# A change to a kernel

A Trainium2 kernel in raw Bass. Each change is traced through the code before it is run; then its result is given, and at the end why.

## The inputs

From the reference program:

~~~python
kernel_name = 'mk_seq_postln_d1_jaxref_r4_667b9b'
~~~

The reference program's inputs, by name, type and shape:

~~~text
L0_attn_hidden_states: float32 [4, 2048, 256]
L0_attn_Wq: float32 [256, 256]
L0_attn_Wk: float32 [256, 256]
L0_attn_Wv: float32 [256, 256]
L0_attn_Wb: float32 [4, 256]
L0_attn_conv_q: float32 [256, 4]
L0_attn_conv_k: float32 [256, 4]
L0_attn_conv_v: float32 [256, 4]
L0_attn_fir_s: float32 [4, 64, 3]
L0_attn_fir_m: float32 [4, 64, 15]
L0_attn_fir_l: float32 [4, 64, 63]
L0_attn_gate_w: float32 [4, 5, 256]
L0_attn_gate_b: float32 [4, 5]
L0_attn_log_temp: float32 [4, 1]
L0_attn_eps_param: float32 [4, 1]
L0_attn_norm_w: float32 [64]
L0_attn_Wo: float32 [256, 256]
L0_ffn_w1_w: float32 [1024, 256]
L0_ffn_w1_s: float32 [1024]
L0_ffn_w2_w: float32 [1024, 256]
L0_ffn_w2_s: float32 [1024]
L0_ffn_h1_w: float32 [1024, 1024]
L0_ffn_h1_s: float32 [1024]
L0_ffn_h2_w: float32 [1024, 1024]
L0_ffn_h2_s: float32 [1024]
L0_ffn_w3_w: float32 [256, 1024]
L0_ffn_w3_s: float32 [256]
~~~

## The kernel

This version passes the check below. Parts that the changes do not touch are left out, as marked.

~~~python
import concourse.bass as bass
from concourse import mybir
from contextlib import ExitStack
f32 = mybir.dt.float32
f32r = mybir.dt.float32r
i32 = mybir.dt.int32
ALU = mybir.AluOpType
ACT = mybir.ActivationFunctionType
AX = mybir.AxisListType
P = 128
BATCH, SEQ, D, HEADS = 4, 2048, 256, 4
DK = D // HEADS
KT = D // P
STEPS = SEQ // P
TOK = BATCH * P
CONV = 4
HALO = CONV - 1
XW = P + HALO
FIRS = (3, 15, 63)
NF = len(FIRS)
WIN = 64
FIRPAD = 3 * WIN
FCH = 8
CH = 32
NQ = P // CH
BH = BATCH * KT
NS = 2 * BH
GRP = STEPS * NS
SLOTS = GRP * NQ // P
# ... lines 30 to 39 stand in the diff
    def __init__(self, nc, sems):
        self.nc, self.ctx, self.sems = nc, ExitStack(), sems
    def sb(self, name, shape, dt=f32):
        return self.ctx.enter_context(self.nc.sbuf_tensor(name, shape, dt))
    def ps(self, name, shape):
        return self.ctx.enter_context(self.nc.psum_tensor(name, shape, f32))
    def sem(self, name):
        return self.sems.enter_context(self.nc.semaphore(name))
    def pair(self, name):
        return [self.sem(f"{name}{i}") for i in range(2)]
# ... lines 50 to 53 left out
    return bass.AP(tensor=ap.tensor, offset=ap.offset, ap=[*ap.ap, [0, n]])
def bcast_mid(ap, n):
    return bass.AP(tensor=ap.tensor, offset=ap.offset, ap=[ap.ap[0], [0, n], *ap.ap[1:]])
def project(nc, sems, io, keep):
    st = Stage(nc, sems)
    with st.ctx:
        w_qkv = st.sb("w_qkv", [P, KT, 3 * D])
        w_gate = st.sb("w_gate", [P, KT, NGATE + HEADS])
        taps = st.sb("taps", [P, 3 * KT, CONV])
        zero = st.sb("zero", [WIN, BATCH, D])
# ... lines 64 to 70 stand in the diff
        vrev = [st.sb(f"vrev{i}", [P, BATCH, D]) for i in range(2)]
# ... lines 72 to 79 stand in the diff
        zeroed = st.sem("p1_zeroed")
        zero_stored = st.sem("p1_zero_stored")
        xt_ready = st.pair("p1_xt_ready")
        proj_ready, tap_done = st.sem("p1_proj_ready"), st.sem("p1_tap_done")
        conv_step, conv_done, silu_done = st.sem("p1_conv_step"), st.sem("p1_conv_done"), st.sem("p1_silu_done")
        sq_done = st.sem("p1_sq_done")
        diag_ready, ktok_ready, vtok_ready, small_ready = (st.sem(f"p1_{n}_ready") for n in ("diag", "ktok", "vtok", "small"))
        diag_out, ktok_out, vtok_out, small_out = (st.sem(f"p1_{n}_out") for n in ("diag", "ktok", "vtok", "small"))
        qk_stored, k_stored, v_stored, r_stored = (st.pair(f"p1_{n}_stored") for n in ("qk", "k", "v", "r"))
        rev_done, vrev_ready, vrev_out = st.sem("p1_rev_done"), st.sem("p1_vrev_ready"), st.sem("p1_vrev_out")
        NL = 4
        CB = 3 * KT
        with nc.Block() as block:
            @block.sync
            def _(sp):
                sp.dma_start(const[:, :], io["const"]).then_inc(loaded, 16)
                sp.dma_start(w_qkv[:, :, :], io["w_qkv"]).then_inc(loaded, 16)
                sp.dma_start(w_gate[:, :, :], io["w_gate"]).then_inc(loaded, 16)
# ... lines 98 to 110 stand in the diff
                    sp.dma_start(io["vr_s"][:, bass.ds(t * -P + (SEQ - P), P), :].rearrange("b p d -> p b d"),
                                 vrev[p][:, :, :]).then_inc(r_stored[p], 16)
                load(0, 0)
                load(1, 1)
                sp.wait_ge(zeroed, 1)
# ... lines 116 to 126 stand in the diff
                    sp.wait_ge(v_stored[p], 8 * STEPS + 16)
                    sp.wait_ge(r_stored[p], 8 * STEPS + 16)
                sp.wait_ge(zero_stored, 16)
# ... lines 130 to 205 stand in the diff
                def silu(t, p, cb):
                    act.wait_ge(conv_done, t * CB + cb + 3)
                    nc.scalar.activation(yT[p][:, cb, :].rearrange("p (b n) -> p b n", b=BATCH),
                                         acc[cb % 3][:, :, :], ACT.Silu).then_inc(silu_done, 1)
# ... lines 210 to 306 stand in the diff
        prm = st.sb("prm", [P, NGATE + 2 * HEADS])
        itemp = st.sb("itemp", [P, HEADS])
        eps = st.sb("eps", [P, HEADS])
        slope = st.sb("slope", [P, HEADS])
        half = st.sb("half", [P, STEPS * BATCH, HEADS])
        lg = st.sb("lg", [P, STEPS * BATCH, HEADS, 5])
        mx = st.sb("mx", [P, STEPS * BATCH * HEADS])
        beta = st.sb("beta", [P, STEPS * BATCH, HEADS])
        ssk = st.sb("ssk", [P, STEPS * BATCH, HEADS])
        gam = st.sb("gam", [P, STEPS, 2, BH])
# ... lines 317 to 323 stand in the diff
        lgf = lg[:, :, :, :].rearrange("p t h f -> p (t h) f")
        blocks = gdiag[:, :, :].rearrange("p t (s j) -> p (t s) j", j=CH)
        def streams(ap):
            return ap.rearrange("p (t b) (k r) -> p t r (b k)", t=STEPS, r=2)
        prm_in, exps, roots = st.sem("p2_prm_in"), st.sem("p2_exps"), st.sem("p2_roots")
# ... lines 329 to 335 stand in the diff
                src = io["prm"]
                sp.dma_start(prm[:, :], bass.AP(tensor=src.tensor, offset=0, ap=[[0, P], [1, NGATE + 2 * HEADS]])).then_inc(prm_in, 16)
                sp.wait_ge(diag_scaled, 1)
                sp.dma_start(io["a_s"], blocks).then_inc(diag_stored, 16)
                sp.wait_ge(diag_stored, 16)
                for q in range(NQ):
                    for g in range(GRP // P):
                        sp.dma_start(tri[:, q * (GRP // P) + g, :, :],
                                     io["a_s"][q * CH:q * CH + CH, g * P:g * P + P, :].rearrange("i g j -> g i j")
                                     ).then_inc(tri_in, 16)
                sp.wait_ge(inv_done, GRP // P)
                for name, buf in (("t_s", inv), ("d_s", tri)):
                    if buf is tri:
                        sp.wait_ge(turned, 1)
                    for q in range(NQ):
                        for g in range(GRP // P):
                            sp.dma_start(io[name][q * CH:q * CH + CH, g * P:g * P + P, :].rearrange("j g i -> g j i"),
                                         buf[:, q * (GRP // P) + g, :, :]).then_inc(inv_stored, 16)
                sp.wait_ge(inv_stored, 16 * 2 * SLOTS)
            @block.scalar
            def _(act):
                act.wait_ge(prm_in, 16)
                nc.scalar.activation(itemp[:, :], prm[:, NGATE:NGATE + HEADS], ACT.Exp, scale=-1.0).then_inc(exps, 1)
                nc.scalar.activation(beta[:, :, :], raw[:, :, NGATE:NGATE + HEADS], ACT.Exp, scale=-1.0).then_inc(exps, 1)
                act.wait_ge(to_exp, 1)
                nc.scalar.activation(lgf, lgf, ACT.Exp).then_inc(exps, 1)
                act.wait_ge(to_root, 1)
                nc.scalar.activation(scales[:, 0, :, :].rearrange("p t (b h) -> p (t b) h", b=BATCH), ssk[:, :, :], ACT.Sqrt)
                nc.scalar.activation(rq[:, :, :], rq[:, :, :], ACT.Sqrt).then_inc(roots, 1)
                act.wait_ge(inv_done, GRP // P)
                nc.scalar.activation(tri[:, :, :, :], inv[:, :, :, :].rearrange("p s c i -> p s i c"), ACT.Copy).then_inc(turned, 1)
            @block.vector
            def _(dve):
                n = [0]
                def link(ins):
                    n[0] += 1
                    ins.then_inc(chain, 1)
# ... lines 373 to 379 stand in the diff
                dve.wait_ge(exps, 1)
                link(nc.vector.tensor_tensor(lg[:, :, :, :], lg[:, :, :, :],
                                             bcast(bcast_mid(itemp[:, :], NT), 5), ALU.mult))
                link(nc.vector.tensor_reduce(mx[:, :], lgf, AX.X, ALU.max))
                nc.vector.tensor_tensor(lgf, lgf, bcast(mx[:, :], 5), ALU.subtract).then_inc(to_exp, 1)
                link(nc.vector.tensor_scalar(eps[:, :], prm[:, NGATE + HEADS:NGATE + 2 * HEADS], 0.0, 0.2, ALU.max, ALU.min))
                link(nc.vector.tensor_scalar(slope[:, :], eps[:, :], -5.0, 1.0, ALU.mult, ALU.add))
                dve.wait_ge(exps, 2)
                link(nc.vector.tensor_scalar(beta[:, :, :], beta[:, :, :], 1.0, None, ALU.add))
# ... lines 389 to 401 left out
                nc.vector.tensor_tensor(blocks, blocks, bcast_mid(const[:, C_DIAG:C_DIAG + CH], GRP),
                                        ALU.mult).then_inc(diag_scaled, 1)
# ... lines 404 to 409 left out
                dve.wait_ge(tri_in, 16 * SLOTS)
                for i in range(1, CH):
                    pr = prod[:, 0:SLOTS * i * i].rearrange("p (s c j) -> p s c j", s=SLOTS, c=i)
                    a = tri[:, :, i, 0:i]
                    a = bass.AP(tensor=a.tensor, offset=a.offset, ap=[a.ap[0], a.ap[1], [0, i], a.ap[2]])
                    link(nc.vector.tensor_tensor(pr, inv[:, :, 0:i, 0:i], a, ALU.mult))
                    link(nc.vector.tensor_reduce(inv[:, :, 0:i, i:i + 1].rearrange("p s c o -> p s (c o)"), pr, AX.X, ALU.add))
                dve.wait_ge(gam_turned, 1)
                for g in range(GRP // P):
# ... lines 419 to 424 stand in the diff
                for g in range(GRP // P):
                    last = nc.tensor.transpose(gamT[:, g, :], gam[:, :, :, :].rearrange("p t r s -> p (t r s)")[:, g * P:g * P + P],
                                               const[:, C_ID:C_ID + P])
                last.then_inc(gam_turned, 1)
def fir(nc, sems, io, keep):
    st = Stage(nc, sems)
    with st.ctx:
        win = [st.sb(f"win{i}", [P, BATCH, 2 * STEPS, DK]) for i in range(2)]
        toe = [st.sb(f"toe{i}", [P, FCH, NF, WIN]) for i in range(2)]
        mixed = [st.sb(f"mixed{i}", [P, STEPS * BATCH, DK]) for i in range(2)]
        part = [[st.sb(f"part{i}{f}", [P, FCH, STEPS * BATCH]) for f in range(NF)] for i in range(2)]
# ... lines 436 to 441 left out
        conv_ready, scaled = st.sem("p3_conv_ready"), st.sem("p3_scaled")
        two_done, mixed_done = st.sem("p3_two_done"), st.sem("p3_mixed_done")
        mixed_stored = st.pair("p3_mixed_stored")
        with nc.Block() as block:
            @block.sync
            def _(sp):
                def windows(h):
                    for b in range(BATCH):
                        src = io["vr_s"]
# ... lines 451 to 453 left out
                def store(h):
                    sp.wait_ge(mixed_done, (h + 1) * NG + 2)
                    for b in range(BATCH):
                        sp.dma_start(io["mix_s"][:, :, b, h * DK:h * DK + DK].rearrange("t p d -> p t d"),
                                     mixed[h % 2][:, b:NT:BATCH, :]).then_inc(mixed_stored[h % 2], 16)
                for h in range(HEADS):
# ... lines 460 to 462 left out
                    for g in range(NG):
# ... lines 464 to 466 left out
                        src = io["firp"]
# ... lines 468 to 473 left out
                for i in range(2):
                    sp.wait_ge(mixed_stored[i], 16 * BATCH * (HEADS // 2 + 1))
            @block.tensor
            def _(pe):
# ... lines 478 to 493 left out
            def _(dve):
                dve.sem_inc(scaled, 2)
                dve.sem_inc(mixed_done, 2)
                for p in range(2):
                    dve.sem_inc(mixed_stored[p], 16 * BATCH)
                with dve.Fori(0, HEADS // 2) as i:
                    for hp in range(2):
                        h = i * 2 + hp
                        for g in range(NG):
# ... lines 503 to 513 left out
                            nc.vector.tensor_tensor(
                                mixed[hp][:, :, g * FCH:g * FCH + FCH].rearrange("p t c -> p c t"),
                                two[g % 2][:, :, :], part[g % 2][2][:, :, :], ALU.add).then_inc(mixed_done, 1)
            @block.gpsimd
            def _(pool):
                with pool.Fori(0, HEADS // 2) as i:
                    for hp in range(2):
                        h = i * 2 + hp
                        for g in range(NG):
                            n = h * NG + g
                            pool.wait_ge(scaled, n + 3)
                            pool.wait_ge(mixed_done, n + 1)
                            nc.gpsimd.tensor_tensor(two[g % 2][:, :, :], part[g % 2][0][:, :, :], part[g % 2][1][:, :, :],
                                                    ALU.add).then_inc(two_done, 1)
def delta(nc, sems, io, keep):
    st = Stage(nc, sems)
    with st.ctx:
# ... lines 531 to 537 left out
        ktok = [st.sb(f"kt{i}", [P, BATCH, D]) for i in range(2)]
# ... lines 539 to 562 left out
        X = [st.ps(f"X{i}", [P, BH // 2, 2, DK]) for i in range(2)]
        Y = [st.ps(f"Y{i}", [P, BH // 2, 2, DK]) for i in range(2)]
        SI = Y[0][:, :, :, :].rearrange("p s r d -> p (s r) d")
        const, scales = keep["const"], keep["scales"]
        ident = const[:, C_ID:C_ID + P]
# ... lines 568 to 575 left out
        power_set, par_in, wo_done, s_zero, d_zero = (st.sem(f"p4_{n}") for n in ("power_set", "par_in", "wo_done", "s_zero", "d_zero"))
        qk_in, kt_in, vt_in, x_in, mix_in, d_in = (st.pair(f"p4_{n}_in") for n in ("qk", "kt", "vt", "x", "mix", "d"))
        round_ready, dve_out, act_out = st.sem("p4_round_ready"), st.sem("p4_dve_out"), st.sem("p4_act_out")
        x_ready, x_done, y_ready, u_done = (st.sem(f"p4_{n}") for n in ("x_ready", "x_done", "y_ready", "u_done"))
        o_ready, s_ready, s_done, o_done = (st.sem(f"p4_{n}") for n in ("o_ready", "s_ready", "s_done", "o_done"))
        v2_done, direct_done, prep_done = st.sem("p4_v2_done"), st.sem("p4_direct_done"), st.sem("p4_prep_done")
        mixed, sq_done, ss_done, rs_done, on_done, st_done, pool_link = (
            st.sem(f"p4_{n}") for n in ("mixed", "sq_done", "ss_done", "rs_done", "on_done", "st_done", "pool_link"))
# ... lines 584 to 594 left out
        with nc.Block() as block:
            @block.sync
            def _(sp):
                sp.dma_start(wo_raw[:, :, :], io["w_o"]).then_inc(par_in, 16)
                sp.dma_start(norm_w[:, :], io["norm_w"]).then_inc(par_in, 16)
                def load(t, p):
                    sp.dma_start(qk[p][:, :, :], row(io["qk_s"], t)).then_inc(qk_in[p], 16)
                    for q in range(NQ):
                        part = slice(q * CH, q * CH + CH)
                        sp.dma_start(ddiag[p][part, :, part], io["d_s"][part, bass.ds(t * NS, NS), :]).then_inc(d_in[p], 16)
                        sp.dma_start(tdiag[p][part, :, part], io["t_s"][part, bass.ds(t * NS, NS), :]).then_inc(d_in[p], 16)
                    sp.dma_start(vtok[p][:, :, :], io["v_s"][:, bass.ds(t * P, P), :].rearrange("b p d -> p b d")).then_inc(vt_in[p], 16)
                    sp.dma_start(ktok[p][:, :, :], row(io["k_s"], t)).then_inc(kt_in[p], 16)
# ... lines 608 to 616 left out
                def store(t, p):
                    sp.wait_ge(x1_done, t + 1)
                    sp.dma_start(row(io["x1_s"], t), y[p][:, :, :]).then_inc(x1_stored[p], 16)
# ... lines 620 to 641 left out
            def _(pe):
# ... lines 643 to 651 left out
                def run(kinds, seq, t, p, n, tp, dve0, act0):
                    for r, (kind, g, _) in enumerate(seq):
# ... lines 654 to 670 left out
                        par, half = g // 2, g % 2
                        if kind in "KNQABC":
                            for j in range(4):
                                s = half * 4 + j
                                b, hh = s // KT, s % KT
                                c = par * BH + s
                                if kind in "KQ":
                                    rows = slice(64 * par, 64 * par + DK)
# ... lines 679 to 694 left out
                def from_state(t, p):
                    pe.wait_ge(s_done, t * 2 + 2)
                    pe.wait_ge(o_done, t * 2 + 2)
                    for s in range(BH):
                        b, hh = s // KT, s % KT
# ... lines 700 to 711 left out
                def outputs(t, p, n):
                    pe.wait_ge(u_done, t * 2 + 2)
                    for s in range(BH):
                        b, hh = s // KT, s % KT
# ... lines 716 to 723 left out
                    for s in range(BH):
                        b, hh = s // KT, s % KT
# ... lines 726 to 732 left out
                def step(t, p, n, nn, seq, dve0, act0, last_c):
                    rest = (seq, t + 1, 1 - p, nn, t - 1, dve0, act0)
                    from_state(t, p)
                    run("K", *rest)
                    run("T", *rest)
                    pe.wait_ge(dve_out, last_c)
                    solve(t, p)
                    run("N", *rest)
                    run("W", *rest)
                    outputs(t, p, n)
                    run("QABC", *rest)
# ... lines 744 to 768 left out
            def arrived(eng, seq, kind, g, round0):
                r = next(i for i, x in enumerate(seq) if x[:2] == (kind, g))
                eng.wait_ge(round_ready, round0 + r + 1)
                return R[r % 4]
# ... lines 773 to 775 left out
            def _(act):
# ... lines 777 to 782 left out
                def step(t, seq, round0, pre, tail):
                    if tail:
                        copy_rounds("T", seq, round0)
                    for i in range(2):
                        act.wait_ge(y_ready, t * 2 + i + 1)
                        nc.scalar.activation(us[:, 4 * i:4 * i + 4, :, :], Y[i][:, :, :, :], ACT.Copy).then_inc(u_done, 1)
                    if pre:
                        copy_rounds("N", seq, round0)
                    act.wait_ge(mixed, t + 1)
                    nc.scalar.activation(osq[:, :, :, :], o[:, :, :, :], ACT.Square).then_inc(sq_done, 1)
# ... lines 793 to 800 left out
            def _(dve):
# ... lines 802 to 825 left out
                def outputs(t, p):
# ... lines 827 to 832 left out
                    for par in range(2):
                        rows = slice(64 * par, 64 * par + DK)
# ... lines 835 to 871 left out
                def step(t, p, ntail, seq, round0, dve0, pre, tail):
# ... lines 873 to 908 left out
            def _(pool):
# ... lines 910 to 953 left out
def round_weights(nc, sems, io, wr, flag, total):
    st = Stage(nc, sems)
    with st.ctx:
        CW = 2048
        NCH = W_END // CW
        raw = [st.sb(f"wraw{i}", [P, CW]) for i in range(2)]
# ... lines 960 to 966 left out
        with nc.Block() as block:
            @block.sync
            def _(sp):
                for c in range(NCH):
                    if c >= 2:
                        sp.wait_ge(diff_done, c - 1)
                    sp.dma_start(raw[c % 2][:, :], io["ffn_w"][:, c * CW:c * CW + CW]).then_inc(raw_in[c % 2], 16)
                sp.wait_ge(flag_done, 1)
                sp.dma_start(io["flag_s"], flag[:, :]).then_inc(flag_stored, 16)
                sp.wait_ge(flag_stored, 16)
            @block.vector
            def _(dve):
                nc.vector.memset(ones[:, :], 1.0)
                for c in range(NCH):
                    dve.wait_ge(raw_in[c % 2], 16 * (c // 2) + 16)
                    nc.vector.tensor_copy(wr[:, c * CW:c * CW + CW], raw[c % 2][:, :]).then_inc(rounded, 1)
                    dve.wait_ge(rounded, c + 1)
                    if c:
                        dve.wait_ge(worst_done, c)
                    nc.vector.tensor_tensor(diff[:, :], raw[c % 2][:, :], wr[:, c * CW:c * CW + CW].bitcast(f32),
                                            ALU.subtract).then_inc(diff_done, 1)
                    dve.wait_ge(diff_done, c + 1)
                    nc.vector.tensor_reduce(worst[:, c:c + 1], diff[:, :], AX.X, ALU.max,
                                            apply_absolute_value=True).then_inc(worst_done, 1)
                dve.wait_ge(worst_done, NCH)
                nc.vector.tensor_reduce(most[:, :], worst[:, :], AX.X, ALU.max).then_inc(most_done, 1)
            @block.tensor
            def _(pe):
                pe.wait_ge(most_done, 1)
                nc.tensor.matmul(total, most[:, :], ones[:, :], start=True, stop=True).then_inc(total_ready, 1)
            @block.scalar
            def _(act):
                act.wait_ge(total_ready, 1)
                nc.scalar.activation(flag[:, :], total, ACT.Copy).then_inc(flag_done, 1)
def ffn(nc, sems, io, keep):
    outer = Stage(nc, sems)
    with outer.ctx:
# ... lines 1004 to 1017 left out
        ident = keep["const"][:, C_ID:C_ID + P]
# ... lines 1019 to 1046 left out
        with nc.Block() as block:
            @block.sync
            def _(sp):
                sp.dma_start(scol[:, :], io["scol"]).then_inc(par_in, 16)
                src = io["srow"]
                sp.dma_start(srow[:, :], bass.AP(tensor=src.tensor, offset=0, ap=[[0, P], [1, D]])).then_inc(par_in, 16)
                def load(t, p):
                    sp.dma_start(x1[p][:, :, :], row(io["x1_s"], t)).then_inc(x_in[p], 16)
                def store(t, p):
                    sp.wait_ge(out_done, t + 1)
                    sp.dma_start(io["out"][:, bass.ds(t * P, P), :].rearrange("b p d -> p b d"), z[p][:, :, :]).then_inc(out_stored[p], 16)
# ... lines 1058 to 1090 left out
            def _(pe):
                def turn(p, n):
                    pe.wait_ge(x_in[p], n * 16 + 16)
                    for k in range(KT):
                        for b in range(BATCH):
                            last = nc.tensor.transpose(T[:, k, b * P:b * P + P], x1[p][:, b, k * P:k * P + P], ident)
                    last.then_inc(tr_ready, 1)
# ... lines 1098 to 1173 left out
            def _(act):
# ... lines 1175 to 1211 left out
            def _(dve):
                dve.wait_ge(par_in, 32)
                dve.sem_inc(f_ready, F0)
                dve.sem_inc(o_free, 1)
                dve.sem_inc(blk_used, 2)
                for p in range(2):
                    dve.sem_inc(out_stored[p], 16)
# ... lines 1219 to 1228 left out
                def layers(t, general, after_first):
                    for m in range(HT):
# ... lines 1231 to 1235 left out
                        nc.vector.scalar_tensor_tensor(out=dst, in0=B[(2 * m + 1) % 4][:, :], scalar=scol[:, HT + m:HT + m + 1],
                                                       in1=gate[m % 2][:, :], op0=ALU.mult, op1=ALU.mult).then_inc(f_ready, 1)
# ... lines 1238 to 1249 left out
                def tail(t, p, n):
                    def scale():
                        dve.wait_ge(o_ready, t + 1)
                        dve.wait_ge(out_stored[p], n * 16 + 16)
                        nc.vector.tensor_tensor(z[p][:, :, :], O[:, :, :], bcast_mid(srow[:, :], BATCH), ALU.mult).then_inc(o_free, 1)
                    def residual():
                        dve.wait_ge(o_free, t + 2)
                        nc.vector.tensor_tensor(z[p][:, :, :], z[p][:, :, :], x1[p][:, :, :], ALU.add).then_inc(z_done, 1)
# ... lines 1258 to 1292 left out
            def _(pool):
                nc.gpsimd.memset(ln_eps[:, :], LN_EPS)
                nc.gpsimd.memset(power[:, :], -0.5).then_inc(power_set, 1)
                pool.wait_ge(power_set, 1)
                def tail(t):
                    pool.wait_ge(var_done, t + 1)
                    nc.gpsimd.tensor_tensor(rstd[:, :], mv[:, :, 1:2].rearrange("p b o -> p (b o)"), ln_eps[:, :],
                                            ALU.add).then_inc(rs_link, 1)
                    pool.wait_ge(rs_link, t + 1)
                    nc.gpsimd.tensor_tensor(rstd[:, :], rstd[:, :], power[:, :], ALU.pow).then_inc(rstd_done, 1)
                def emit(general):
                    with pool.Fori(0, STEPS) as t:
                        tail(t)
                either(pool, emit)
# ... lines 1307 to 1312 left out
                "const": whole.sb("const", [P, C_END]),
# ... lines 1314 to 1318 left out
                keep["raw"] = early.sb("raw", [P, STEPS * BATCH, NRAW])
                keep["gdiag"] = early.sb("gdiag", [P, 2 * STEPS, BH * CH])
# ... lines 1321 to 1325 left out
def host_layout(np, a):
# ... lines 1327 to 1329 left out
    xt = np.stack([cols[:, :, t * P:t * P + XW] for t in range(STEPS)])
    xt = xt.reshape(STEPS, BATCH, KT, P, XW).transpose(0, 3, 2, 1, 4)
# ... lines 1332 to 1335 left out
    w_qkv = np.concatenate([kmajor(g[n]) for n in ("Wq", "Wk", "Wv")], axis=2)
    w_gate = np.concatenate([kmajor(g["gate_w"].reshape(NGATE, D)), kmajor(g["Wb"])], axis=2)
    taps = np.concatenate([g[n].reshape(KT, P, CONV) for n in ("conv_q", "conv_k", "conv_v")]).transpose(1, 0, 2)
    firp = np.zeros((D, NF, FIRPAD), np.float32)
    for f, (n, k) in enumerate(zip(("fir_s", "fir_m", "fir_l"), FIRS)):
        firp[:, f, WIN - 1:WIN - 1 + k] = g[n].reshape(D, k)[:, ::-1]
    prm = np.concatenate([g["gate_b"].reshape(-1), g["log_temp"].reshape(-1), g["eps_param"].reshape(-1)])[None]
    ffn_w = np.concatenate([kmajor(g[n]).reshape(P, -1) for n in ("w1_w", "w2_w", "h1_w", "h2_w", "w3_w")], axis=1)
    scol = np.concatenate([columns(g[n]) for n in ("w1_s", "w2_s", "h1_s", "h2_s")], axis=1)
    i, j = np.arange(P)[:, None], np.arange(P)[None, :]
    const = np.zeros((P, C_END), np.float32)
    const[:, C_ID:C_ID + P] = i == j
# ... lines 1348 to 1353 stand in the diff
            "norm_w": np.concatenate([g["norm_w"]] * 2)[:, None]}
SCRATCH = {
    "qk_s": (STEPS, P, 2 * KT, TOK),
    "k_s": (STEPS, P, BATCH, D),
    "v_s": (BATCH, SEQ, D),
    "vr_s": (BATCH, SEQ + WIN, D),
    "a_s": (P, GRP, CH),
    "d_s": (P, GRP, CH),
    "t_s": (P, GRP, CH),
# ... lines 1363 to 1366 left out
def kernel(**inputs):
# ... lines 1368 to 1372 left out
    io = {k[3:]: nc.dram_tensor(k, v.shape, f32, kind="ExternalInput").ap() for k, v in arrays.items()}
    for k, shape in SCRATCH.items():
        io[k] = nc.dram_tensor(k, shape, f32).ap()
    io["out"] = nc.dram_tensor("out", (BATCH, SEQ, D), f32, kind="ExternalOutput").ap()
# ... lines 1377 to 1379 left out
~~~

## The check

Each version is built for the chip and then run in the instruction-level simulator with its race detector on. The run must end, and the outputs must be finite and agree with the reference within bounds. A version can fail by a data race, a semaphore race, a deadlock, NaN or inf, wrong values, a read of memory that it has not written, or a refusal by the build. The simulator fills memory that was never written with NaN and refuses most reads of bytes that still belong to an earlier tile. The race detector takes semaphore waits and drains, with what follows from them, as order. Queue order serves between TensorE's matmuls and transposes, except in the row-tile case below; on another engine it does not order a compute instruction's write after an earlier compute instruction's read, whatever the distance. It also counts as data races, when nothing orders them, two engines on one PSUM bank and 32-partition quadrant, reads included; two matmuls from different row tiles of one tiling mode into one bank and quadrant; and two Pool instructions in which different Q7 cores both read or both write the same 16 partitions, the cores being counted from each operand's start partition. A wait on an engine's compute instruction covers its earlier compute instructions. Most reads of SBUF or PSUM bytes last written under another tensor's name are refused, padding included.

## Change 1, to the kernel above

~~~diff
--- before.py
+++ after.py
@@ -30,10 +30,10 @@
 HID = 1024
 HT = HID // P
 NGATE = HEADS * 5
-NRAW = NGATE + HEADS + 2 * HEADS
+NRAW = NGATE + HEADS + HEADS
 LN_EPS = 1e-5
 L2_EPS = 1e-6
-C_ID, C_OFF, C_ATT, C_DIAG, C_SEL, C_END = 0, P, 2 * P, 3 * P, 3 * P + CH, 3 * P + CH + 2
+C_ID, C_OFF, C_ATT, C_DIAG, C_ONE, C_SEL, C_END = 0, P, 2 * P, 3 * P, 3 * P + CH, 3 * P + 2 * CH, 3 * P + 2 * CH + 2
 W1, W2, H1, H2, W3 = 0, KT * HID, 2 * KT * HID, 2 * KT * HID + HT * HID, 2 * KT * HID + 2 * HT * HID
 W_END = W3 + HT * D
 class Stage:
@@ -64,7 +64,7 @@
         xt = [st.sb(f"xt{i}", [P, KT, BATCH, XW]) for i in range(2)]
         acc = [st.sb(f"acc{i}", [P, BATCH, P]) for i in range(3)]
         yT = [st.sb(f"yT{i}", [P, 3 * KT, TOK]) for i in range(2)]
-        sq = st.sb("sq", [P, 2 * KT, TOK])
+        sq = st.sb("sq", [P, KT, TOK])
         ktok = [st.sb(f"ktok{i}", [P, BATCH, D]) for i in range(2)]
         vtok = [st.sb(f"vtok{i}", [P, BATCH, D]) for i in range(2)]
         yrev = [st.sb(f"yrev{i}", [P, KT, BATCH, P]) for i in range(2)]
@@ -72,8 +72,8 @@
         proj = [st.ps(f"proj{i}", [P, BATCH, 2 * P]) for i in range(2)]
         side = [st.ps(f"side{i}", [P, 512]) for i in range(2)]
         tok = st.ps("tok", [P, BATCH, D])
-        gates = side[0][:, 256:256 + BATCH * 24].rearrange("p (b n) -> p b n", b=BATCH)
-        norms = side[1][:, 256:256 + BATCH * 8].rearrange("p (b n) -> p b n", b=BATCH)
+        gates = side[0][:, 0:BATCH * 24].rearrange("p (b n) -> p b n", b=BATCH)
+        norms = side[1][:, 0:BATCH * HEADS].rearrange("p (b n) -> p b n", b=BATCH)
         const, raw, gdiag = keep["const"], keep["raw"], keep["gdiag"]
         ident, headsel = const[:, C_ID:C_ID + P], const[:, C_SEL:C_SEL + 2]
         loaded = st.sem("p1_loaded")
@@ -98,13 +98,16 @@
                 sp.dma_start(taps[:, :, :], io["taps"]).then_inc(loaded, 16)
                 def load(t, p):
                     sp.dma_start(xt[p][:, :, :, :], row(io["xt"], t)).then_inc(xt_ready[p], 16)
-                def store(t, p):
+                def store(t, p, more):
                     n = t + 1
                     sp.wait_ge(silu_done, n * CB - KT)
                     sp.dma_start(row(io["qk_s"], t), yT[p][:, 0:2 * KT, :]).then_inc(qk_stored[p], 16)
+                    if more:
+                        sp.wait_ge(small_ready, n)
+                        load(t + 2, p)
                     sp.wait_ge(ktok_out, n)
                     sp.dma_start(row(io["k_s"], t), ktok[p][:, :, :]).then_inc(k_stored[p], 16)
-                    sp.wait_ge(vtok_out, n + 1)
+                    sp.wait_ge(vtok_out, n)
                     sp.dma_start(io["v_s"][:, bass.ds(t * P, P), :].rearrange("b p d -> p b d"),
                                  vtok[p][:, :, :]).then_inc(v_stored[p], 16)
                     sp.wait_ge(vrev_out, n + 1)
@@ -116,11 +119,9 @@
                 sp.dma_start(io["vr_s"][:, SEQ:SEQ + WIN, :].rearrange("b p d -> p b d"), zero[:, :, :]).then_inc(zero_stored, 16)
                 with sp.Fori(0, STEPS // 2 - 1) as i:
                     for p in range(2):
-                        store(i * 2 + p, p)
-                        sp.wait_ge(small_ready, i * 2 + p + 1)
-                        load(i * 2 + p + 2, p)
+                        store(i * 2 + p, p, True)
                 for p in range(2):
-                    store(STEPS - 2 + p, p)
+                    store(STEPS - 2 + p, p, False)
                 for p in range(2):
                     sp.wait_ge(qk_stored[p], 8 * STEPS)
                     sp.wait_ge(k_stored[p], 8 * STEPS + 16)
@@ -130,76 +131,68 @@
             @block.tensor
             def _(pe):
                 pe.wait_ge(loaded, 16 * NL)
-                def products(t, p):
-                    for cb in range(CB):
-                        pe.wait_ge(conv_done, t * CB + cb + 1)
-                        for half in range(2):
-                            for k in range(KT):
-                                last = nc.tensor.matmul(
-                                    proj[cb % 2][:, 2 * half:2 * half + 2, 0:XW], w_qkv[:, k, cb * P:cb * P + P],
-                                    xt[p][:, k, 2 * half:2 * half + 2, :], start=(k == 0), stop=(k == KT - 1))
-                        last.then_inc(proj_ready, 1)
-                def after(t, p):
+                def products(t, p, cb):
+                    pe.wait_ge(conv_done, t * CB + cb + 1)
+                    for half in range(2):
+                        for k in range(KT):
+                            last = nc.tensor.matmul(
+                                proj[cb % 2][:, 2 * half:2 * half + 2, 0:XW], w_qkv[:, k, cb * P:cb * P + P],
+                                xt[p][:, k, 2 * half:2 * half + 2, :], start=(k == 0), stop=(k == KT - 1))
+                    last.then_inc(proj_ready, 1)
+                def turn(src):
+                    for b in range(BATCH):
+                        for hh in range(KT):
+                            last = nc.tensor.transpose(tok[:, b, hh * P:hh * P + P], src(hh, b), ident)
+                    return last
+                def keys(t, p):
                     pe.wait_ge(silu_done, t * CB + 2 * KT)
                     pe.wait_ge(vrev_out, t + 1)
-                    pe.wait_ge(diag_out, t + 1)
                     pe.wait_ge(small_out, t + 1)
-                    for b in range(BATCH):
-                        for hh in range(KT):
-                            last = nc.tensor.transpose(tok[:, b, hh * P:hh * P + P],
-                                                       yT[p][:, KT + hh, b * P:b * P + P], ident)
-                    last.then_inc(ktok_ready, 1)
+                    turn(lambda hh, b: yT[p][:, KT + hh, b * P:b * P + P]).then_inc(ktok_ready, 1)
                     for b in range(BATCH):
                         for hh in range(KT):
                             for par in range(2):
                                 kk = yT[p][64 * par:64 * par + DK, KT + hh, :]
-                                c = (b * KT + hh) * CH
-                                for q in range(NQ):
-                                    part = kk[:, b * P + q * CH:b * P + q * CH + CH]
-                                    last = nc.tensor.matmul(side[par][q * CH:q * CH + CH, c:c + CH], part, part,
+                                c = (b * KT + hh) * 2 * CH
+                                for q in range(0, NQ, 2):
+                                    part = kk[:, b * P + q * CH:b * P + (q + 2) * CH]
+                                    last = nc.tensor.matmul(side[par][q * CH:(q + 2) * CH, c:c + 2 * CH], part, part,
                                                             start=True, stop=True)
                     last.then_inc(diag_ready, 1)
-                    pe.wait_ge(diag_out, t + 2)
+                def small(t, p):
+                    pe.wait_ge(diag_out, t + 1)
                     for b in range(BATCH):
                         for k in range(KT):
                             nc.tensor.matmul(gates[:, b, :], xt[p][:, k, b, HALO:XW], w_gate[:, k, :],
                                              start=(k == 0), stop=(k == KT - 1))
                     pe.wait_ge(sq_done, t + 1)
-                    for j in range(2):
-                        for hh in range(KT):
-                            for b in range(BATCH):
-                                c = j * HEADS + 2 * hh
-                                last = nc.tensor.matmul(norms[:, b, c:c + 2], sq[:, j * KT + hh, b * P:b * P + P],
-                                                        headsel, start=True, stop=True)
+                    for hh in range(KT):
+                        for b in range(BATCH):
+                            last = nc.tensor.matmul(norms[:, b, 2 * hh:2 * hh + 2], sq[:, hh, b * P:b * P + P],
+                                                    headsel, start=True, stop=True)
                     last.then_inc(small_ready, 1)
+                def values(t, p):
                     pe.wait_ge(silu_done, t * CB + CB)
                     pe.wait_ge(ktok_out, t + 1)
-                    for b in range(BATCH):
-                        for hh in range(KT):
-                            last = nc.tensor.transpose(tok[:, b, hh * P:hh * P + P],
-                                                       yT[p][:, 2 * KT + hh, b * P:b * P + P], ident)
-                    last.then_inc(vtok_ready, 1)
+                    turn(lambda hh, b: yT[p][:, 2 * KT + hh, b * P:b * P + P]).then_inc(vtok_ready, 1)
+                def back_to_front(t, p):
                     pe.wait_ge(rev_done, t * KT + KT)
-                    pe.wait_ge(vtok_out, t + 2)
-                    for b in range(BATCH):
-                        for hh in range(KT):
-                            last = nc.tensor.transpose(tok[:, b, hh * P:hh * P + P], yrev[p][:, hh, b, :], ident)
-                    last.then_inc(vrev_ready, 1)
-                def arrived(p, n):
+                    pe.wait_ge(vtok_out, t + 1)
+                    turn(lambda hh, b: yrev[p][:, hh, b, :]).then_inc(vrev_ready, 1)
+                after = {0: keys, 1: small, 2: values, 4: back_to_front}
+                def step(t, p, n, follow):
                     pe.wait_ge(xt_ready[p], n * 16 + 16)
-                arrived(0, 0)
-                products(0, 0)
-                arrived(1, 0)
-                products(1, 1)
-                after(0, 0)
-                with pe.Fori(1, STEPS // 2) as i:
-                    arrived(0, i)
-                    products(i * 2, 0)
-                    after(i * 2 - 1, 1)
-                    arrived(1, i)
-                    products(i * 2 + 1, 1)
-                    after(i * 2, 0)
-                after(STEPS - 1, 1)
+                    for cb in range(CB):
+                        products(t, p, cb)
+                        if follow and cb in after:
+                            after[cb](t - 1, 1 - p)
+                step(0, 0, 0, False)
+                with pe.Fori(0, STEPS // 2 - 1) as i:
+                    step(i * 2 + 1, 1, i, True)
+                    step(i * 2 + 2, 0, i + 1, True)
+                step(STEPS - 1, 1, STEPS // 2 - 1, True)
+                for piece in after.values():
+                    piece(STEPS - 1, 1)
             @block.scalar
             def _(act):
                 act.wait_ge(loaded, 16 * NL)
@@ -210,97 +203,104 @@
                     if cb >= 2 * KT:
                         nc.scalar.activation(yrev[p][:, cb - 2 * KT, :, :][:, :, ::-1], acc[cb % 3][:, :, :],
                                              ACT.Silu).then_inc(rev_done, 1)
-                def tile(t, p):
+                def keys_out(t, p, n):
+                    act.wait_ge(ktok_ready, t + 1)
+                    act.wait_ge(k_stored[p], n * 16 + 16)
+                    nc.scalar.activation(ktok[p][:, :, :], tok[:, :, :], ACT.Copy).then_inc(ktok_out, 1)
+                    act.wait_ge(diag_ready, t + 1)
+                    for par in range(2):
+                        for q in range(NQ):
+                            rows = slice(q * CH, q * CH + CH)
+                            src = side[par][rows, :].rearrange("p (s e c) -> p e s c", e=2, c=CH)[:, q % 2, :, :]
+                            last = nc.scalar.activation(
+                                gdiag[rows, bass.ds(t * 2 + par, 1), :].rearrange("p o (s c) -> p (o s) c", c=CH), src, ACT.Copy)
+                    last.then_inc(diag_out, 1)
+                def reversed_out(t, p, n):
+                    act.wait_ge(vrev_ready, t + 1)
+                    act.wait_ge(r_stored[p], n * 16 + 16)
+                    nc.scalar.activation(vrev[p][:, :, :], tok[:, :, :], ACT.Copy).then_inc(vrev_out, 1)
+                def step(t, p, n, follow, fresh):
                     for cb in range(CB):
                         act.wait_ge(proj_ready, t * CB + cb + 1)
                         if cb >= 3:
                             act.wait_ge(silu_done, t * CB + cb - 2)
                         nc.scalar.activation(acc[cb % 3][:, :, :], proj[cb % 2][:, :, HALO:XW], ACT.Copy,
                                              scale=taps[:, cb, HALO:CONV]).then_inc(tap_done, 1)
+                        if follow and cb == 0:
+                            keys_out(t - 1, 1 - p, n)
                         if cb >= 1:
+                            if cb == 1 and not fresh:
+                                act.wait_ge(qk_stored[p], (n + 1 - p) * 16)
+                                act.wait_ge(sq_done, t - 1)
                             silu(t, p, cb - 1)
+                        if follow and cb == 4:
+                            reversed_out(t - 1, 1 - p, n)
                     silu(t, p, CB - 1)
                     act.wait_ge(silu_done, t * CB + CB)
                     act.wait_ge(rev_done, t * KT + KT)
-                def copies(t, p):
-                    for par in range(2):
-                        act.wait_ge(diag_ready, t + 1)
-                        last = nc.scalar.activation(gdiag[:, bass.ds(t * 2 + par, 1), :], side[par][:, 0:BH * CH].rearrange("p (o n) -> p o n", o=1), ACT.Copy)
-                    last.then_inc(diag_out, 1)
-                    act.wait_ge(ktok_ready, t + 1)
-                    nc.scalar.activation(ktok[p][:, :, :], tok[:, :, :], ACT.Copy).then_inc(ktok_out, 1)
-                    act.wait_ge(vrev_ready, t + 1)
-                    nc.scalar.activation(vrev[p][:, :, :], tok[:, :, :], ACT.Copy).then_inc(vrev_out, 1)
-                act.sem_inc(diag_out, 1)
                 act.sem_inc(vrev_out, 1)
                 for p in range(2):
                     act.sem_inc(k_stored[p], 16)
                     act.sem_inc(r_stored[p], 16)
-                tile(0, 0)
-                tile(1, 1)
-                copies(0, 0)
+                step(0, 0, 0, False, True)
+                step(1, 1, 0, True, True)
                 with act.Fori(1, STEPS // 2) as i:
-                    for p in range(2):
-                        t = i * 2 + p
-                        act.wait_ge(qk_stored[p], i * 16)
-                        act.wait_ge(vrev_ready, t - 1)
-                        act.wait_ge(sq_done, t - 1)
-                        tile(t, p)
-                        act.wait_ge(k_stored[1 - p], (i + p) * 16)
-                        act.wait_ge(r_stored[1 - p], (i + p) * 16)
-                        copies(t - 1, 1 - p)
-                act.wait_ge(k_stored[1], 8 * STEPS)
-                act.wait_ge(r_stored[1], 8 * STEPS)
-                copies(STEPS - 1, 1)
+                    step(i * 2, 0, i - 1, True, False)
+                    step(i * 2 + 1, 1, i, True, False)
+                keys_out(STEPS - 1, 1, STEPS // 2 - 1)
+                reversed_out(STEPS - 1, 1, STEPS // 2 - 1)
             @block.vector
             def _(dve):
                 dve.wait_ge(loaded, 16 * NL)
                 dve.sem_inc(conv_done, 2)
-                dve.sem_inc(vtok_out, 1)
                 dve.sem_inc(small_out, 1)
                 for p in range(2):
                     dve.sem_inc(v_stored[p], 16)
-                def tile(t):
-                    for cb in range(CB):
-                        dve.wait_ge(tap_done, t * CB + cb + 1)
-                        for j in range(HALO):
-                            if j:
-                                dve.wait_ge(conv_step, (t * CB + cb) * (HALO - 1) + j)
-                            nc.vector.scalar_tensor_tensor(
-                                out=acc[cb % 3][:, :, :], in0=proj[cb % 2][:, :, j:j + P], scalar=taps[:, cb, j:j + 1],
-                                in1=acc[cb % 3][:, :, :], op0=ALU.mult, op1=ALU.add,
-                            ).then_inc(conv_step if j < HALO - 1 else conv_done, 1)
-                def copies(t, p):
+                def convolution(t, cb):
+                    dve.wait_ge(tap_done, t * CB + cb + 1)
+                    for j in range(HALO):
+                        if j:
+                            dve.wait_ge(conv_step, (t * CB + cb) * (HALO - 1) + j)
+                        nc.vector.scalar_tensor_tensor(
+                            out=acc[cb % 3][:, :, :], in0=proj[cb % 2][:, :, j:j + P], scalar=taps[:, cb, j:j + 1],
+                            in1=acc[cb % 3][:, :, :], op0=ALU.mult, op1=ALU.add,
+                        ).then_inc(conv_step if j < HALO - 1 else conv_done, 1)
+                def small_copies(t):
                     dve.wait_ge(small_ready, t + 1)
                     nc.vector.tensor_copy(raw[:, bass.ds(t * BATCH, BATCH), 0:24], gates[:, :, :])
-                    nc.vector.tensor_copy(raw[:, bass.ds(t * BATCH, BATCH), 24:32], norms[:, :, :]).then_inc(small_out, 1)
+                    nc.vector.tensor_copy(raw[:, bass.ds(t * BATCH, BATCH), 24:24 + HEADS], norms[:, :, :]).then_inc(small_out, 1)
+                def values_out(t, p, n):
                     dve.wait_ge(vtok_ready, t + 1)
+                    dve.wait_ge(v_stored[p], n * 16 + 16)
                     nc.vector.tensor_copy(vtok[p][:, :, :], tok[:, :, :]).then_inc(vtok_out, 1)
-                tile(0)
-                tile(1)
-                copies(0, 0)
-                with dve.Fori(1, STEPS // 2) as i:
-                    for p in range(2):
-                        t = i * 2 + p
-                        tile(t)
-                        dve.wait_ge(v_stored[1 - p], (i + p) * 16)
-                        copies(t - 1, 1 - p)
-                dve.wait_ge(v_stored[1], 8 * STEPS)
-                copies(STEPS - 1, 1)
+                def step(t, p, n, follow):
+                    for cb in range(CB):
+                        convolution(t, cb)
+                        if follow and cb == 1:
+                            small_copies(t - 1)
+                        if follow and cb == 2:
+                            values_out(t - 1, 1 - p, n)
+                step(0, 0, 0, False)
+                with dve.Fori(0, STEPS // 2 - 1) as i:
+                    step(i * 2 + 1, 1, i, True)
+                    step(i * 2 + 2, 0, i, True)
+                step(STEPS - 1, 1, STEPS // 2 - 1, True)
+                small_copies(STEPS - 1)
+                values_out(STEPS - 1, 1, STEPS // 2 - 1)
             @block.gpsimd
             def _(pool):
                 nc.gpsimd.memset(zero[:, :, :], 0.0).then_inc(zeroed, 1)
-                def squares(t, p):
-                    pool.wait_ge(silu_done, t * CB + 2 * KT)
-                    if p or not isinstance(t, int):
+                def squares(t, p, first):
+                    pool.wait_ge(silu_done, t * CB + KT)
+                    if not first:
                         pool.wait_ge(small_ready, t)
-                    nc.gpsimd.tensor_tensor(sq[:, :, :], yT[p][:, 0:2 * KT, :], yT[p][:, 0:2 * KT, :],
+                    nc.gpsimd.tensor_tensor(sq[:, :, :], yT[p][:, 0:KT, :], yT[p][:, 0:KT, :],
                                             ALU.mult).then_inc(sq_done, 1)
-                squares(0, 0)
-                squares(1, 1)
+                squares(0, 0, True)
+                squares(1, 1, False)
                 with pool.Fori(1, STEPS // 2) as i:
                     for p in range(2):
-                        squares(i * 2 + p, p)
+                        squares(i * 2 + p, p, False)
 def weights(nc, sems, io, keep):
     st = Stage(nc, sems)
     with st.ctx:
@@ -317,7 +317,8 @@
         rq = st.sb("rq", [P, STEPS * BATCH, HEADS])
         tri = st.sb("tri", [P, SLOTS, CH, CH])
         inv = st.sb("inv", [P, SLOTS, CH, CH])
-        prod = st.sb("prod", [P, SLOTS * (CH - 1) * (CH - 1)])
+        prod = st.sb("prod", [P, GRP * CH])
+        kk = st.sb("kk", [P, STEPS, 2, BH])
         gamT = st.ps("gamT", [P, GRP // P, P])
         const, raw, gdiag, pw, scales = keep["const"], keep["raw"], keep["gdiag"], keep["pw"], keep["scales"]
         NT = STEPS * BATCH
@@ -329,7 +330,7 @@
         chain, to_exp, to_root = st.sem("p2_chain"), st.sem("p2_to_exp"), st.sem("p2_to_root")
         diag_scaled, diag_stored, tri_in = st.sem("p2_diag_scaled"), st.sem("p2_diag_stored"), st.sem("p2_tri_in")
         inv_done, inv_stored = st.sem("p2_inv_done"), st.sem("p2_inv_stored")
-        gam_turned, turned = st.sem("p2_gam_turned"), st.sem("p2_turned")
+        gam_turned, turned, diag_picked = st.sem("p2_gam_turned"), st.sem("p2_turned"), st.sem("p2_diag_picked")
         with nc.Block() as block:
             @block.sync
             def _(sp):
@@ -373,7 +374,12 @@
                     dve.wait_ge(chain, n[0])
                 nc.vector.memset(inv[:, :, :, :], 0.0)
                 nc.vector.tensor_scalar(rq[:, :, :], raw[:, :, 24:24 + HEADS], L2_EPS, None, ALU.add)
-                nc.vector.tensor_scalar(ssk[:, :, :], raw[:, :, 28:28 + HEADS], L2_EPS, None, ALU.add).then_inc(to_root, 1)
+                dve.wait_ge(diag_picked, 1)
+                link(nc.vector.tensor_reduce(kk[:, :, :, :].rearrange("p t r s -> p (t r s)"),
+                                             prod[:, :].rearrange("p (g j) -> p g j", j=CH), AX.X, ALU.add))
+                for par in range(2):
+                    last = nc.vector.tensor_scalar(streams(ssk[:, :, :])[:, :, par, :], kk[:, :, par, :], L2_EPS, None, ALU.add)
+                last.then_inc(to_root, 1)
                 dve.wait_ge(prm_in, 16)
                 link(nc.vector.tensor_tensor(lg[:, :, :, :].rearrange("p t h f -> p t (h f)"), raw[:, :, 0:NGATE],
                                              bcast_mid(prm[:, 0:NGATE], NT), ALU.add))
@@ -419,6 +425,10 @@
                     part = inv[:, g:SLOTS:GRP // P, :, :]
                     nc.vector.tensor_tensor(part, part, bcast(gamT[:, g, :].rearrange("p (q c) -> p q c", q=NQ), CH),
                                             ALU.mult).then_inc(inv_done, 1)
+            @block.gpsimd
+            def _(pool):
+                nc.gpsimd.tensor_tensor(prod[:, :].rearrange("p (g j) -> p g j", j=CH), blocks,
+                                        bcast_mid(const[:, C_ONE:C_ONE + CH], GRP), ALU.mult).then_inc(diag_picked, 1)
             @block.tensor
             def _(pe):
                 pe.wait_ge(diag_scaled, 1)
@@ -1348,6 +1358,7 @@
     const[:, C_OFF:C_OFF + P] = j // CH > i // CH
     const[:, C_ATT:C_ATT + P] = j >= i
     const[:, C_DIAG:C_DIAG + CH] = np.where(np.arange(CH)[None, :] < i % CH, -1.0, 0.0)
+    const[:, C_ONE:C_ONE + CH] = np.arange(CH)[None, :] == i % CH
     const[:, C_SEL:C_SEL + 2] = i // DK == np.arange(2)[None, :]
     return {"x": x, "xt": xt, "w_qkv": w_qkv, "w_gate": w_gate, "taps": taps, "firp": firp, "prm": prm, "ffn_w": ffn_w,
             "scol": scol, "srow": g["w3_s"][None], "const": const, "w_o": kmajor(g["Wo"]),
~~~

### Trace

1. The hunks in order.
 - Constants: NRAW 32→28; C_ONE = 416, C_SEL = 448, C_END = 450.
 - `project` buffers: `sq` is halved to [P, 2, 512]. `gates` and `norms` move to column 0 of `side[0]` and `side[1]`.
 - Sync: the load moves into `store`; the `vtok_out` wait drops from n+1 to n.
 - PE: `products` runs per cb, with pieces of the previous tile placed after cb 0, 1, 2 and 4; diagonal matmuls become 64×64.
 - ACT: `keys_out` after tap 0, `reversed_out` after cb 4, eight quadrant copies into `gdiag`, no initial `diag_out`.
 - DVE: small and value copies are interleaved, and there is no initial `vtok_out`. Pool squares q only.
 - `weights`: `prod` becomes 8192 floats, with a new `kk`, semaphore `diag_picked` and a Pool product; `ssk` comes from the diagonal of K·Kᵀ. Host: the C_ONE table.

2. Diagonal layout. `c = (b * KT + hh) * 2 * CH` gives 8 streams × 64 = 512 columns, one full bank per `side`. For q = 0 or 2 the output rows are q*32 to q*32+63, starting at 0 or 64, with K = 64 at partition 0 or 64. Rows of odd q need columns 32..63 of the pair. ACT's view `"p (s e c) -> p e s c"` indexed by `q % 2` picks exactly those. The destination `(o s)` merges strides 256 and 32 (8*32 = 256). Both shapes are [32, 8, 32].

3. Do two row tiles meet in one bank? par 0 writes only `side[0]`, par 1 only `side[1]`; those are different banks. Every diagonal matmul has start and stop, so clearing the bank's written bits, as the Trainium skill's PSUM page describes, harms nothing. Gates accumulate k = 0, 1 back to back for each b.

4. Gates and norms now lie on the diagonal's bytes. Could `small(u)` overwrite unread blocks? It first does `pe.wait_ge(diag_out, t + 1)`; with no initial increment, that means copies 0..u are done. The increment is on the last of eight copies, which covers the earlier ones. Could `keys(u)` overwrite unread gates? `small_out >= u+1`, with one initial unit, means DVE copies 0..u-1 are done. The removed `diag_out` wait in `keys` follows from these: `small(u-1)` has already waited for it.

5. `tok` passes through three users. `keys(u)`: `vrev_out` u+1 with one initial unit, so reversed copies through u-1 are done. `values(u)`: `ktok_out` u+1 with none initial. `back_to_front(u)`: `vtok_out` u+1, initial removed, so value copy u is done. Sync's `vtok_out, n` is t+1, also right; `vrev_out, n + 1` keeps the initial unit.

6. Progress, for a middle step t with u = t-1.
 - PE: P0, keys, P1, small, P2, values, P3, P4, back, P5.
 - ACT: tap0, keys_out, tap1, silu0, tap2, silu1, tap3, silu2, tap4, silu3, reversed_out, tap5, silu4, silu5.
 - DVE: conv0, conv1, small, conv2, values, conv3..5.

 P1 needs the last convolution of tile u, which precedes this step on DVE. `small` needs `diag_out`, which ACT gives before tap1. `values` needs `ktok_out`, also already given. P3 needs conv1, P4 needs conv2, and P5 needs conv3. DVE reaches conv3 after `values_out`, whose transposes precede P3. `back` needs `values_out`; `reversed_out` sits after silu3, which needs conv3, and that needs only tap3 and the value copy. No cycle appears.

7. Sync's part in that. `store(t)` waits silu 3 of t, stores qk, waits `small_ready` t+1, then loads t+2. `small(t)` runs in step t+1, whose input was loaded by `store(t-1)` or up front. Step t+1 needs only the qk store of t-1 and k, v, r stores of t-2. For t = 13 the load is tile 15; t = 14, 15 have `more` False. The load overwrites `xt[p]` after `small(t)`, behind all products of t in PE order.

8. Buffer counts. ACT `step(2, 0, 0)`: `qk_stored[0] >= (0+1-0)*16` = 16, tile 0. `step(3, 1, 1)`: `(1+1-1)*16` = 16 on [1], tile 1. `step(15,1,7)`: 112, seven odd stores. `keys_out(1,1,0)` asks 16, the initial amount; `keys_out(2,0,1)` asks 32, initial plus tile 0; `keys_out(15,1,7)` asks 128, initial plus seven. r uses the same numbers. DVE `values_out(14,0,7)` asks 128, also initial plus seven. Sync ends at 128 for qk and 144 for k, v, r. Each slot has one DMA outstanding per semaphore, because its producer waits for the former store.

9. The removed `vrev_ready` wait guarded `yT` and `yrev`. Tile t overwrites what `keys`, `values` and `back_to_front` of t-2 read. Those ran in PE step t-1, before P0 of step t, and ACT has waited that product's `proj_ready`. The Trainium skill states that TensorE's matmuls complete in program order, and the check counts the wait as covering them. Pool's reads are covered by `act.wait_ge(sq_done, t - 1)`.

10. `acc` and `proj`: a tap with cb >= 3 waits for silu cb-3; cb 0..2 follow the end-of-step waits on `silu_done` and `rev_done`. `products` waits for the convolution two indices back, which itself followed the tap read. Pool's `squares` waits for two silus, the q blocks, and for `small_ready` t before reusing `sq`. Tile 1 passes first=False and waits for 1; `small(0)` needs only square 0.

11. `weights`: Pool reads `blocks` and C_ONE, both from the earlier block, and writes all of `prod`. DVE later rewrites `blocks` in place; is the Pool read ordered before it? `dve.wait_ge(diag_picked, 1)` precedes it in DVE order. `prod`'s first DVE overwrite comes after the linked reduce, whose `chain` wait is made at once. Its largest slice is 8*31*31 = 7688 ≤ 8192. The Pool operands are SBUF fp32 on equal partitions, which is legal.

12. Values: row i keeps column i % 32, so the sum is k·k for that token. `kk` is (t, r, s), the same as gdiag's (2t+par)*8+s. `streams(ssk)` gives [P, 16, 8] with head = 2*hh+par, matching. Two adds fill `ssk`; `to_root` sits on the second and covers `rq` too. q norms occupy raw 24..27, the last four of NRAW.

13. Space: `prod` grows by 2016 bytes, `kk` is 1024, const grows 128, raw shrinks 1024, `sq` shrinks 4096. The full total cannot be formed from printed lines, nor can other uses of the name `kk`.

14. No fault was found. The riskiest access is the gates matmul over the diagonal's bytes, closed by `pe.wait_ge(diag_out, t + 1)`, with `small_out` closing the return. The forecast is a pass; what remains is unseen space and names.

Verdict before the run: it passes the check (chance of passing: 87 in 100).

### Result

The version passed the check.

## Why change 1 passed

A near version deadlocked:

~~~text
DeadlockException: Deadlock detected!
simulate(): machine quiescent with 22 timeline(s) still parked — deadlock:
  Core 0: ACT waits for SP, SP waits for DVE, DVE waits for ACT.
  The program has branches, so an instruction said to be still to come may never run.
  Core 0: ACT is stuck at I-1001 (EventSemaphore, just before kernel.py:201): p1_qk_stored1 (Sem120) is 16 and must be >= 32. SP I-120 (DMACopy, kernel.py:104) adds 16 on each pass of its loop, and SP is stuck in that loop at I-10502; 1 more instruction would add to it.
[cut]
~~~

From that version to this one:

~~~diff
--- before.py
+++ after.py
@@ -231,5 +231,5 @@
                         if cb >= 1:
                             if cb == 1 and not fresh:
-                                act.wait_ge(qk_stored[p], (n + p) * 16)
+                                act.wait_ge(qk_stored[p], (n + 1 - p) * 16)
                                 act.wait_ge(sq_done, t - 1)
                             silu(t, p, cb - 1)
~~~

The place most easily broken is the reuse of `yT[p]`: `silu` of tile t must wait for the `qk_s` store of tile t-2, and for no later one. `qk_stored` starts at zero, and each store of that parity adds 16.

The calls are `step(i * 2, 0, i - 1, True, False)` and `step(i * 2 + 1, 1, i, True, False)`, so n means different things for the two parities. `(n + 1 - p) * 16` gives i*16 in both: the stores through tile t-2.

The near version's `(n + p) * 16` asks (i+1)*16 on odd tiles. At tile 3 that is 32, while only tile 1's store has landed, which is the message's "is 16 and must be >= 32". The second 16 comes from tile 3's own store, behind `sp.wait_ge(silu_done, n * CB - KT)`, and ACT reaches those silus only after this wait.

The rest of the reported ring is likely SP in `store(2)` on `vtok_out`, DVE before `values_out` on `tap_done` of cb 2, and ACT before that tap.

On even tiles the near formula asks only (i-1)*16, one store too few, so tile 2 would wait for zero. The near run got past tile 2, and its message as printed names only the deadlock.

The deciding rule comes from the code: a wait may count only increments that can occur before it.

On a chip. No chip run of this version is shown, and a pass in the simulator leaves that open.

The trace in hindsight. The forecast was right. Step 8 decided it: it recounted `(0+1-0)*16` and `(1+1-1)*16` as 16 each, and tile 15's 112 as seven odd stores, which is exactly the wait the near version got wrong. Step 7 added that step t+1 needs "only the qk store of t-1", so no store of the running tile is awaited. The pass settles step 13's open doubts about total space and the reuse of the name `kk`, which rested on left-out lines.

To carry over. When a loop with two buffers is unrolled by parity and the counter passed in differs between the two calls, evaluate each buffer-reuse wait for the first even and the first odd trip. Check that it asks for exactly the stores through tile t-2, since one more deadlocks and one fewer leaves the reuse unordered unless another wait orders it.
